# Pass-4 tensor-engine schedule (turn and projection of the mixed rows, hand-over to pass 5) and the batching of the scaled-y preparation on the vector engine

A Trainium2 kernel in raw Bass, reviewed for correctness before it was run.

## The reference

~~~python
import numpy as np
import jax
import jax.numpy as jnp
def _softmax(x, axis=-1):
    return jax.nn.softmax(x, axis=axis)
def _gelu(x):
    return jax.nn.gelu(x, approximate=True)
def _silu(x):
    return jax.nn.silu(x)
def _sigmoid(x):
    return jax.nn.sigmoid(x)
def _layernorm(x, axis=-1, eps=1e-05):
    m = jnp.mean(x, axis=axis, keepdims=True)
    v = jnp.var(x, axis=axis, keepdims=True)
    return (x - m) / jnp.sqrt(v + eps)
def _scatter_add(tgt, idx, src, axis=0):
    return tgt.at[idx].add(src)
def _segment_sum(src, seg, n):
    return jax.ops.segment_sum(src, seg, n)
kernel_name = 'mk_adj_resnorm_d4_adj_r2_037baf'
def setup_inputs(seed: int=0):
    np.random.seed(seed)
    _w = jnp.asarray
    def _rec_inputs():
        import jax
        import jax.numpy as jnp
        _gk = jax.random.key(seed)
        x = -0.000929 + 1 * jax.random.normal(jax.random.fold_in(_gk, 1), (4096, 128), jnp.float32)
        _a = jax.random.bernoulli(jax.random.fold_in(_gk, 2), 0.00390625, (4096, 4096))
        _a = jnp.logical_or(_a, jnp.swapaxes(_a, -1, -2))
        _a = jnp.logical_or(_a, jnp.eye(4096, dtype=bool))
        _af = _a.astype(jnp.float32)
        _af = _af * jax.random.uniform(jax.random.fold_in(_gk, 3), (4096, 4096), jnp.float32, 0.05, 5.41998)
        adj = _af
        return (x, adj)
    x, adj = _rec_inputs()
    def _L0_gnn_setup():
        import jax, jax.numpy as jnp
        import numpy as np
        IN_F, OUT_F = (128, 128)
        R, LEV, N = (2, 2, 4096)
        JD = (R - 1) * LEV + 1
        key = jax.random.key(seed)
        ks = jax.random.split(key, 7)
        x = jax.random.normal(ks[0], (N, IN_F), dtype=jnp.float32)
        d_list = jax.random.uniform(ks[1], (JD, N), dtype=jnp.float32)
        U = jax.random.normal(ks[2], (N, N), dtype=jnp.float32)
        Vt = jax.random.normal(ks[3], (N, N), dtype=jnp.float32)
        bound = float(np.sqrt(6.0 / (IN_F + OUT_F)))
        weight = jax.random.uniform(ks[4], (IN_F, OUT_F), dtype=jnp.float32, minval=-bound, maxval=bound)
        filt = jax.random.uniform(ks[5], (JD, N), dtype=jnp.float32, minval=0.9, maxval=1.1)
        bias = jnp.zeros((OUT_F,), dtype=jnp.float32)
        return {'x': x, 'd_list': d_list, 'U': U, 'Vt': Vt, 'weight': weight, 'filt': filt, 'bias': bias}
    _L0_gnn_all = _L0_gnn_setup()
    _L0_gnn_in = {k: v for k, v in _L0_gnn_all.items() if k in ('d_list', 'weight', 'filt', 'bias')}
    del _L0_gnn_all
    def _L1_gnn_setup():
        import jax, jax.numpy as jnp
        import numpy as np
        N = 4096
        H = 128
        key = jax.random.key(seed)
        k_x, k_A, k_W = jax.random.split(key, 3)
        x = jax.random.normal(k_x, (N, H), dtype=jnp.float32)
        A = jax.random.uniform(k_A, (N, N), dtype=jnp.float32)
        alpha = jnp.array([0.5], dtype=jnp.float32)
        bound = 1.0 / np.sqrt(H)
        W = jax.random.uniform(k_W, (H, H), dtype=jnp.float32, minval=-bound, maxval=bound)
        b = jnp.zeros((H,), dtype=jnp.float32)
        t = jnp.zeros((1,), dtype=jnp.float32)
        return {'t': t, 'x': x, 'A': A, 'alpha': alpha, 'W': W, 'b': b}
    _L1_gnn_all = _L1_gnn_setup()
    _L1_gnn_in = {k: v for k, v in _L1_gnn_all.items() if k in ('t', 'alpha', 'W', 'b')}
    del _L1_gnn_all
    def _L2_gnn_setup():
        import jax, jax.numpy as jnp
        import numpy as np
        def _lap_mul(A, x):
            d = 1.0 / jnp.sqrt(jnp.sum(A, axis=-1))
            return d[:, None] * (A @ (d[:, None] * x))
        key = jax.random.key(seed)
        k1, k2, k3, k4, k5, k6 = jax.random.split(key, 6)
        N, D_IN, D_OUT = (2048, 128, 128)
        x = jax.random.normal(k1, (N, D_IN), dtype=jnp.float32)
        A = jax.random.uniform(k2, (N, N), dtype=jnp.float32)
        s1 = 1.0 / np.sqrt(D_IN)
        W1 = jax.random.uniform(k3, (D_IN, D_OUT), minval=-s1, maxval=s1, dtype=jnp.float32)
        b1 = jax.random.uniform(k4, (D_OUT,), minval=-s1, maxval=s1, dtype=jnp.float32)
        W2 = jax.random.uniform(k5, (D_IN, D_OUT), minval=-s1, maxval=s1, dtype=jnp.float32)
        b2 = jax.random.uniform(k6, (D_OUT,), minval=-s1, maxval=s1, dtype=jnp.float32)
        return {'x': x, 'A': A, 'W1': W1, 'b1': b1, 'W2': W2, 'b2': b2, 'sigma': 1, 'k': 4}
    _L2_gnn_all = _L2_gnn_setup()
    _L2_gnn_in = {k: v for k, v in _L2_gnn_all.items() if k in ('W1', 'b1', 'W2', 'b2')}
    del _L2_gnn_all
    def _L3_gnn_setup():
        import jax, jax.numpy as jnp
        import numpy as np
        IN_DIM = 128
        OUT_DIM = 128
        N = 8192
        key = jax.random.key(seed)
        k_x, k_adj, k_w, k_b = jax.random.split(key, 4)
        x = jax.random.normal(k_x, (N, IN_DIM), dtype=jnp.float32)
        adj = jax.random.uniform(k_adj, (N, N), dtype=jnp.float32)
        bound = 1.0 / np.sqrt(2 * IN_DIM)
        W = jax.random.uniform(k_w, (OUT_DIM, 2 * IN_DIM), dtype=jnp.float32, minval=-bound, maxval=bound)
        b = jax.random.uniform(k_b, (OUT_DIM,), dtype=jnp.float32, minval=-bound, maxval=bound)
        return {'x': x, 'adj': adj, 'W': W, 'b': b}
    _L3_gnn_all = _L3_gnn_setup()
    _L3_gnn_in = {k: v for k, v in _L3_gnn_all.items() if k in ('W', 'b')}
    del _L3_gnn_all
    return {'x': x, 'adj': adj, 'L0_gnn_d_list': _L0_gnn_in['d_list'], 'L0_gnn_weight': _L0_gnn_in['weight'], 'L0_gnn_filt': _L0_gnn_in['filt'], 'L0_gnn_bias': _L0_gnn_in['bias'], 'L1_gnn_t': _L1_gnn_in['t'], 'L1_gnn_alpha': _L1_gnn_in['alpha'], 'L1_gnn_W': _L1_gnn_in['W'], 'L1_gnn_b': _L1_gnn_in['b'], 'L2_gnn_W1': _L2_gnn_in['W1'], 'L2_gnn_b1': _L2_gnn_in['b1'], 'L2_gnn_W2': _L2_gnn_in['W2'], 'L2_gnn_b2': _L2_gnn_in['b2'], 'L3_gnn_W': _L3_gnn_in['W'], 'L3_gnn_b': _L3_gnn_in['b']}
def reference(x, adj, L0_gnn_d_list, L0_gnn_weight, L0_gnn_filt, L0_gnn_bias, L1_gnn_t, L1_gnn_alpha, L1_gnn_W, L1_gnn_b, L2_gnn_W1, L2_gnn_b1, L2_gnn_W2, L2_gnn_b2, L3_gnn_W, L3_gnn_b):
    import jax
    import jax.numpy as jnp
    def _L0_gnn_ref(x, d_list, U, Vt, weight, filt, bias):
        import jax, jax.numpy as jnp
        import numpy as np
        IN_F, OUT_F = (128, 128)
        R, LEV, N = (2, 2, 4096)
        JD = (R - 1) * LEV + 1
        xw = x @ weight
        Vxw = Vt @ xw
        scale = jnp.sum(d_list * filt * d_list, axis=0)
        out = U @ (scale[:, None] * Vxw)
        return out + bias
    def _L1_gnn_ref(t, x, A, alpha, W, b):
        import jax, jax.numpy as jnp
        import numpy as np
        N = 4096
        H = 128
        a = alpha[0]
        A_prime = a * A
        diag = jnp.diagonal(A_prime) + (1.0 - a)
        A_prime = A_prime.at[jnp.arange(N), jnp.arange(N)].set(diag)
        out_degree = A_prime.sum(axis=1)
        inv_deg = jnp.where(out_degree == 0.0, 0.0, 1.0 / out_degree)
        x = inv_deg[:, None] * A_prime @ x
        x = x @ W.T + b
        return jax.nn.relu(x)
    def _L2_gnn_ref(x, A, W1, b1, W2, b2, sigma, k):
        import jax, jax.numpy as jnp
        import numpy as np
        def _lap_mul(A, x):
            d = 1.0 / jnp.sqrt(jnp.sum(A, axis=-1))
            return d[:, None] * (A @ (d[:, None] * x))
        z = _lap_mul(A, x) @ W1 + b1
        z = jax.nn.leaky_relu(z, negative_slope=0.1)
        sq = jnp.sum(z * z, axis=-1)
        d2 = sq[:, None] + sq[None, :] - 2.0 * (z @ z.T)
        d2 = jnp.maximum(d2, 0.0)
        S = jnp.sqrt(d2 + 1e-10)
        S = jnp.exp(-S / (2.0 * sigma))
        order = jnp.argsort(-S, axis=-1)
        ranks = jnp.argsort(order, axis=-1)
        S = jnp.where(ranks < k, S, 0.0)
        A2 = S + A
        out = _lap_mul(A2, x) @ W2 + b2
        return out
    def _L3_gnn_ref(x, adj, W, b):
        import jax, jax.numpy as jnp
        import numpy as np
        IN_DIM = 128
        OUT_DIM = 128
        N = 8192
        h_N = jnp.matmul(adj, x)
        h_cat = jnp.concatenate([x, h_N], axis=-1)
        out = jnp.maximum(jnp.einsum('nd,od->no', h_cat, W) + b, 0.0)
        return out
    x = _layernorm(x + _L0_gnn_ref(x, L0_gnn_d_list, adj, adj, L0_gnn_weight, L0_gnn_filt, L0_gnn_bias), axis=-1)
    x = _layernorm(x + _L1_gnn_ref(L1_gnn_t, x, adj, L1_gnn_alpha, L1_gnn_W, L1_gnn_b), axis=-1)
    x = _layernorm(x + _L2_gnn_ref(x, adj, L2_gnn_W1, L2_gnn_b1, L2_gnn_W2, L2_gnn_b2, 1, 4), axis=-1)
    x = _layernorm(x + _L3_gnn_ref(x, adj, L3_gnn_W, L3_gnn_b), axis=-1)
    return x
_drawn_inputs = setup_inputs
def setup_inputs(seed=0):
    import zlib
    import numpy as np
    out = dict(_drawn_inputs(seed))
    spreads = {'L0_gnn_bias': (0.0, 0.8), 'L1_gnn_b': (0.0, 0.1)}
    factors = {'L2_gnn_W1': 8.0, 'L2_gnn_b1': 8.0, 'L3_gnn_b': 8.0}
    for name, (base, spread) in spreads.items():
        noise = np.random.default_rng([zlib.crc32(name.encode()), seed]).standard_normal(out[name].shape)
        drawn = base * np.exp(spread * noise) if base else spread * noise
        out[name] = jnp.asarray(drawn.astype(out[name].dtype))
    for name, factor in factors.items():
        out[name] = (out[name] * factor).astype(out[name].dtype)
    return out
~~~

## The kernel before

This version passed the check below.

Parts that the change does not touch are left out, as marked.

~~~python
from contextlib import ExitStack
import concourse.bass as bass
from concourse import mybir
F32 = mybir.dt.float32
F16 = mybir.dt.float16
BF16 = mybir.dt.bfloat16
U32 = mybir.dt.uint32
ALU = mybir.AluOpType
ACT = mybir.ActivationFunctionType
AXX = mybir.AxisListType.X
P = 128
CHUNK = 512
TPC = CHUNK // P
KEPT = 7
UNIT = 5
LAG = 3
TOP = 4
LAST = 5
A_SCALE = 64.0
Z_SCALE = 16.0
Y_SCALE = {-1: 256.0, 0: 16.0, 1: 128.0, 2: 512.0, 3: 512.0, 4: 128.0}
OPERAND = [0, 1, 0, 1, 1, 0]
def gnn_kernel(nc, x, adj, d_list, w0, filt, bias0, alpha, w1, b1, wz, bz, w2, b2, w3, b3, out):
    N, D = x.shape
    JD = d_list.shape[0]
    KT = N // P
    NCH = N // CHUNK
    NAT_UNITS = KT // TPC
    UPC = (KT - KEPT) // UNIT
    assert D == P and UPC * UNIT + KEPT == KT and NCH % 2 == 0
    at_dram = nc.dram_tensor("at_scratch", [NCH, UPC, P, UNIT * 2 * CHUNK], F16).ap()
    x_dram = [None, nc.dram_tensor("x1_scratch", [N, D], F32).ap(), nc.dram_tensor("x2_scratch", [N, D], F32).ap(),
              nc.dram_tensor("x3_scratch", [N, D], F32).ap()]
    x_dram[0] = x
    y_dram = nc.dram_tensor("y_scratch", [N, D], F32).ap()
    with ExitStack() as ctx:
        def sb(name, shape, dt):
            return ctx.enter_context(nc.sbuf_tensor(name, shape, dt))
        def ps(name, shape, dt=F32):
            return ctx.enter_context(nc.psum_tensor(name, shape, dt))
        def sem(name):
            return ctx.enter_context(nc.semaphore(name))
# ... lines 43 to 54 left out
        near = [region[:, region_elems - (s + 1) * 2 * N:region_elems - s * 2 * N].bitcast(F32) for s in range(2)]
        y_all = near[0].rearrange("p (t f) -> p t f", t=KT)
        Y_SLOT = (region_elems - 2 * N) // slot_elems
        sqT = region[:, 0:N].bitcast(BF16)
# ... lines 59 to 84 left out
        dinv = sb("dinv", [P, KT], F32)
        dinv2 = inv_deg
        droot = sb("droot", [P, KT], F32)
        stats = sb("stats", [P, TPC, 6], F32)
# ... lines 89 to 97 left out
        S = sb("S", [P, KT, TOP], F32)
# ... lines 99 to 128 left out
        mix_ready = sem("mix_ready")
        x2_loaded, y_scaled, y_stored = sem("x2_loaded"), sem("y_scaled"), sem("y_stored")
        def nth(passes, p, c):
            return passes.index(p) * NCH + c + 1
        ALL = [0, 1, 2, 3, 4, 5]
        XT = [2, 3, 4, 5]
        XTS = [2, 4, 5]
        XIN = [1, 2, 4, 5]
        YOP = [0, 1, 2, "y", 4]
# ... lines 138 to 146 left out
        def rows(t, c):
            return t[bass.ds(c * CHUNK, CHUNK), :].rearrange("(t p) f -> p t f", p=P)
        def per_row(v, c):
            return v[:, bass.ds(c * TPC, TPC)].unsqueeze(2).to_broadcast([P, TPC, D])
        def over_tiles(v):
# ... lines 152 to 154 left out
        def _(sp):
            sp.dma_start(x0, x.rearrange("(t p) f -> p t f", p=P)).then_inc(x0_loaded, 16)
            def load_natural(c, par, m):
                for u in range(NAT_UNITS):
                    s = u % 4
                    if not (isinstance(c, int) and c == 0 and u < 4):
                        before = c * NAT_UNITS + (u - 4) + 1
                        sp.wait_ge(tr_done, before * TPC)
                        sp.nop(nofuse=True)
                        half = c * (NAT_UNITS // 2) + (u - 4) // 2 + 1
                        sp.wait_ge(rows_summed_dve if u % 2 == 0 else rows_summed_act, half)
                    sp.dma_start(nat[s], adj[bass.ds(c * CHUNK, CHUNK), u * CHUNK:(u + 1) * CHUNK]
                                 .rearrange("(t p) k -> p t k", p=P)).then_inc(nat_loaded[s], 16)
# ... lines 168 to 174 left out
            def stream(p):
                def units(c, par, m):
                    for u in range(UPC):
                        if p == 4 and isinstance(c, int) and c == 0 and u == Y_SLOT:
                            sp.wait_ge(y_stored, 16)
                            sp.wait_ge(yop_ready, nth(YOP, "y", NCH - 1))
# ... lines 181 to 190 left out
            sp.wait_ge(near_used, KT - 1)
            sp.dma_start(y_all, x_dram[2].rearrange("(t p) f -> p t f", p=P)).then_inc(x2_loaded, 16)
            sp.wait_ge(near_used, KT)
            stream(4)
            stream(5)
        @block.gpsimd
        def _(pool):
# ... lines 198 to 228 left out
            def residual_pass(p, source):
                if p > 1:
                    pool.wait_ge(xout_stored, 16 * nth(XIN, p, -1))
                each_chunk(pool, lambda c, par, m: load_xin(p, source, c, p == 1 and isinstance(c, int) and c == 0))
            residual_pass(1, x_dram[0])
            residual_pass(2, x_dram[1])
# ... lines 235 to 238 left out
            def gather_pass(c, par, m):
                pool.wait_ge(idx_ready, c + 1)
                for t in range(TPC):
                    if not (isinstance(c, int) and c == 0 and t < 2):
                        pool.wait_ge(gath_used, c * TPC + t - 1)
                    pool.nop(nofuse=True)
# ... lines 245 to 252 left out
        def act_epilogue(act, p, c, par):
            n = nth(ALL, p, c)
            if p in (2, 4, 5):
                act.wait_ge(xT_full, nth(XT, p, c))
                if not (p == 2 and isinstance(c, int) and c == 0):
                    act.wait_ge(nat_full, n - 1)
                    act.wait_ge(hT_ready, n - 1)
                nc.scalar.activation(xT[:, :], pxT[:, :], ACT.Copy,
                                     scale=one_alpha[:, 0:1] if p == 2 else 1.0).then_inc(xT_ready, 1)
            if p in (0, 1, 3, 5):
                act.wait_ge(acc_full, n)
                if not (p == 0 and isinstance(c, int) and c == 0):
                    act.wait_ge(nat_full, n - 1)
                nc.scalar.activation(hT[:, :], acc[par][:, :], ACT.Copy,
# ... lines 267 to 275 left out
        def _(act):
# ... lines 277 to 279 left out
            def split_high(c, par, m):
                for kt in range(KT):
# ... lines 282 to 285 left out
                    else:
                        u = (kt - KEPT) // UNIT
                        s = (par * UPC + u) % 2
                        if (kt - KEPT) % UNIT == 0 and not (isinstance(c, int) and c * UPC + u < 2):
                            before = c * UPC + u - 1
                            act.wait_ge(stage_used, before)
                            act.wait_ge(stage_stored[s], 16 * (m * UPC + (par * UPC + u) // 2))
                        dst = stage[s][:, (kt - KEPT) % UNIT, 0, :]
                    nc.scalar.activation(dst, pt[kt % 4][:, :], ACT.Copy, scale=A_SCALE).then_inc(high_done, 1)
                    if kt % 8 == 6:
                        u = kt // TPC
                        act.wait_ge(nat_loaded[u % 4], 16 * (c * 2 + u // 4 + 1))
                        if u == 1 and not (isinstance(c, int) and c < 2):
                            act.wait_ge(rows_closed, c - 1)
                        if not (isinstance(c, int) and c == 0 and u == 1):
                            act.wait_ge(rows_summed_act, c * (NAT_UNITS // 2) + u // 2)
                        for t in range(TPC):
# ... lines 303 to 306 left out
                        last.then_inc(rows_summed_act, 1)
                    if kt == 8 and not (isinstance(c, int) and c == 0):
                        act_epilogue(act, 0, c - 1, 1 - par)
            each_chunk(act, split_high)
# ... lines 311 to 318 left out
            def copy_near(i, par):
                if not (isinstance(i, int) and i < 2):
                    act.wait_ge(near_used, i - 1)
                for j in range(NCH):
# ... lines 323 to 335 left out
            nc.scalar.activation(droot[:, :], droot[:, :], ACT.Sqrt).then_inc(root_ready, 1)
            act.wait_ge(y_scaled, NCH)
            act.dma_start(y_dram.rearrange("(t p) f -> p t f", p=P), y_all).then_inc(y_stored, 16)
            for p in (4, 5):
                each_chunk(act, lambda c, par, m, p=p: act_epilogue(act, p, c, par))
            act.wait_ge(xout_stored, 16 * nth(XIN, 5, NCH - 1))
        @block.vector
        def _(dve):
# ... lines 344 to 350 left out
            def counted(kind, c, body):
                if isinstance(c, int) and c == 0:
                    start_of[kind] = count[0]
                else:
                    count[0] = c * steps_of[kind] + start_of[kind]
                before = count[0]
                body()
                if isinstance(c, int) and c == 0:
                    steps_of[kind] = count[0] - before
            def close(kind, chunks=NCH):
                count[0] = start_of[kind] + chunks * steps_of[kind]
            def split(p, src, c):
                k = 3 if p == "y" else p
                buf = yop[OPERAND[k + 1]]
                hi, lo = buf[:, 0, bass.ds(c * TPC, TPC), :], buf[:, 1, bass.ds(c * TPC, TPC), :]
                step(nc.vector.tensor_scalar(hi, src, Y_SCALE[k], None, ALU.mult))
                nc.vector.scalar_tensor_tensor(lo, src, Y_SCALE[k], hi, ALU.mult, ALU.subtract).then_inc(yop_ready, 1)
            def layernorm(p, c):
                for t in range(TPC):
# ... lines 370 to 376 left out
                step(nc.vector.reciprocal(rstd[:, :], std[:, :]))
                if not (p == 1 and isinstance(c, int) and c == 0):
                    dve.wait_ge(xout_stored, 16 * (nth(XIN, p, c) - 1))
                for t in range(TPC):
                    last = nc.vector.tensor_scalar(xout[:, t, :], t_nat[:, t, :], mv[:, t, 0:1], rstd[:, t:t + 1],
                                                   ALU.subtract, ALU.mult)
                last.then_inc(xout_ready, 1)
                dve.wait_ge(xout_ready, nth(XIN, p, c))
            def give_indices(c, par):
                nc.vector.tensor_copy(idx_chunk[par][:, :, :], idx[:, bass.ds(c * TPC, TPC), :]).then_inc(idx_ready, 1)
            def mix(c, tiles):
                for t in tiles:
# ... lines 389 to 391 left out
                    step(nc.vector.tensor_tensor(g[:, :, :], g[:, :, :], weight.unsqueeze(2).to_broadcast([P, TOP, D]),
                                                 ALU.mult))
                    nc.vector.tensor_reduce(mixed[:, t, :], g[:, :, :].rearrange("p r f -> p f r"), AXX, ALU.add
                                            ).then_inc(gath_used, 1)
# ... lines 396 to 398 left out
            def epilogue(p, c, par):
                n = nth(ALL, p, c)
                last_chunk = isinstance(c, int) and c == NCH - 1
                if p == 4 and not (isinstance(c, int) and c >= NCH - 2):
                    give_indices(c + 2, par)
                if p in (2, 4):
                    dve.wait_ge(xT_ready, nth(XTS, p, c))
                    dve.wait_ge(acc_full, n)
                    dve.wait_ge(nat_full, n - 1)
                    factor = alpha_acc[:, 0:1] if p == 2 else 1.0 / (A_SCALE * Y_SCALE[3])
                    nc.vector.scalar_tensor_tensor(hT[:, :], acc[par][:, :], factor, xT[:, :], ALU.mult,
                                                   ALU.add).then_inc(hT_ready, 1)
                if p == 4 and not last_chunk:
                    mix(c + 1, (0, 1))
                dve.wait_ge(nat_full, n)
                if p == 0:
                    nc.vector.tensor_tensor(t_nat[:, :, :], pnat[:, :, :], per_row(scale, c), ALU.mult).then_inc(nat_read, 1)
                    dve.wait_ge(nat_read, n)
                    split(0, t_nat[:, :, :], c)
                    return
                if p == 1:
                    dve.wait_ge(xin_loaded, 16 * nth(XIN, p, c))
                    nc.vector.tensor_tensor(t_nat[:, :, :], pnat[:, :, :], xin[:, :, :], ALU.add).then_inc(nat_read, 1)
                    dve.wait_ge(nat_read, n)
                    dve.sem_inc(xin_free, 1)
                    step(nc.vector.tensor_tensor(t_nat[:, :, :], t_nat[:, :, :], over_tiles(bias[1]), ALU.add))
                if p in (2, 3, 4):
                    factor = {2: inv_deg, 3: dinv, 4: dinv2}[p]
                    nc.vector.tensor_tensor(t_nat[:, :, :], pnat[:, :, :], per_row(factor, c), ALU.mult).then_inc(nat_read, 1)
                    dve.wait_ge(nat_read, n)
                    step(nc.vector.tensor_tensor(t_nat[:, :, :], t_nat[:, :, :], over_tiles(bias[p]), ALU.add))
                if p == 5:
                    nc.vector.tensor_tensor(t_nat[:, :, :], pnat[:, :, :], over_tiles(bias[5]), ALU.add).then_inc(nat_read, 1)
                    dve.wait_ge(nat_read, n)
                if p in (2, 4, 5):
                    dve.wait_ge(xin_loaded, 16 * nth(XIN, p, c))
                    if p == 4:
                        step(nc.vector.tensor_tensor(t_nat[:, :, :], t_nat[:, :, :], xin[:, :, :], ALU.add))
                    else:
                        step(nc.vector.scalar_tensor_tensor(t_nat[:, :, :], t_nat[:, :, :], 0.0, xin[:, :, :],
                                                            ALU.max, ALU.add))
                    dve.sem_inc(xin_free, 1)
                if p == 3:
                    if isinstance(c, int) and c == 0:
                        dve.wait_ge(xout_stored, 16 * nth(XIN, 2, NCH - 1))
                    else:
                        dve.wait_ge(xT_full, nth(XT, 3, c) - 1)
                    step(nc.vector.scalar_tensor_tensor(xout[:, :, :], t_nat[:, :, :], 0.1, t_nat[:, :, :],
                                                        ALU.mult, ALU.max))
                    dve.sem_inc(z_ready, 1)
                    step(nc.vector.tensor_tensor(xin[:, :, :], xout[:, :, :], xout[:, :, :], ALU.mult))
                    step(nc.vector.tensor_reduce(sq[:, bass.ds(c * TPC, TPC)], xin[:, :, :], AXX, ALU.add))
                    dve.wait_ge(xT_full, nth(XT, 3, c))
                    zh = zT[:, 0, bass.ds(c * CHUNK, CHUNK)]
                    step(nc.vector.tensor_scalar(zh, pxT[:, :], Z_SCALE, None, ALU.mult))
                    nc.vector.scalar_tensor_tensor(zT[:, 1, bass.ds(c * CHUNK, CHUNK)], pxT[:, :], Z_SCALE, zh,
                                                   ALU.mult, ALU.subtract).then_inc(zT_read, 1)
                    return
                layernorm(p, c)
                if p == 2:
                    step(nc.vector.tensor_tensor(t_nat[:, :, :], xout[:, :, :], per_row(dinv, c), ALU.mult))
                    split(2, t_nat[:, :, :], c)
                elif p != LAST:
                    split(p, xout[:, :, :], c)
                if p == 4 and not last_chunk:
                    mix(c + 1, (2, 3))
            dve.wait_ge(x0_loaded, 16)
            step(nc.vector.tensor_scalar(yop[0][:, 0, :, :], x0, Y_SCALE[-1], None, ALU.mult))
            nc.vector.scalar_tensor_tensor(yop[0][:, 1, :, :], x0, Y_SCALE[-1], yop[0][:, 0, :, :],
                                           ALU.mult, ALU.subtract).then_inc(y0_ready, 1)
            dve.wait_ge(par_loaded, 16 * PARAMS)
            rows_j = JD * KT
            step(nc.vector.tensor_tensor(hT[0:rows_j, P:2 * P], hT[0:rows_j, 0:P], hT[0:rows_j, P:2 * P], ALU.mult))
            step(nc.vector.tensor_tensor(hT[0:rows_j, 0:P], hT[0:rows_j, 0:P], hT[0:rows_j, P:2 * P], ALU.mult))
            dve.sem_inc(setup_dve, 1)
            dve.wait_ge(setup_pe, 1)
            nc.vector.tensor_copy(wT[:, :, :], pt[0][:, 0:3 * D].rearrange("p (w f) -> p w f", w=3)).then_inc(setup_dve, 1)
            dve.wait_ge(setup_pe, 2)
            nc.vector.tensor_reduce(scale[:, :], pt[1][:, 0:rows_j].rearrange("p (j t) -> p t j", j=JD), AXX,
                                    ALU.add).then_inc(setup_dve, 1)
            nc.vector.tensor_scalar(one_alpha[:, :], alpha_c[:, :], -1.0, 1.0, ALU.mult, ALU.add).then_inc(setup_dve, 1)
            nc.vector.tensor_scalar(alpha_acc[:, :], alpha_c[:, :], 1.0 / (A_SCALE * Y_SCALE[1]), None,
                                    ALU.mult).then_inc(setup_dve, 1)
            dve.wait_ge(setup_dve, SETUP_DVE)
            def split_low(c, par, m):
                for kt in range(KT):
                    g = c * KT + kt
                    dve.wait_ge(high_done, g + 1)
                    if kt < KEPT:
                        hi = kept[:, bass.ds(c, 1), kt, 0, :].rearrange("p c n -> p (c n)")
                        lo = kept[:, bass.ds(c, 1), kt, 1, :].rearrange("p c n -> p (c n)")
                    else:
                        s = (par * UPC + (kt - KEPT) // UNIT) % 2
                        hi, lo = (stage[s][:, (kt - KEPT) % UNIT, h, :] for h in range(2))
                    nc.vector.scalar_tensor_tensor(lo, pt[kt % 4][:, :], A_SCALE, hi, ALU.mult,
                                                   ALU.subtract).then_inc(low_done, 1)
                    if kt % 8 == 2:
                        u = kt // TPC
                        dve.wait_ge(nat_loaded[u % 4], 16 * (c * 2 + u // 4 + 1))
                        nc.vector.tensor_reduce(rs_part[par][:, u, :], nat[u % 4], AXX, ALU.add
                                                ).then_inc(rows_summed_dve, 1)
                    if kt == 16 and not (isinstance(c, int) and c == 0):
                        counted(0, c - 1, lambda: epilogue(0, c - 1, 1 - par))
                dve.wait_ge(rows_summed_dve, (c + 1) * (NAT_UNITS // 2))
                dve.wait_ge(rows_summed_act, (c + 1) * (NAT_UNITS // 2))
                nc.vector.tensor_reduce(rs[:, bass.ds(c * TPC, TPC)], rs_part[par][:, :, :].rearrange("p u t -> p t u"),
                                        AXX, ALU.add).then_inc(rows_closed, 1)
            each_chunk(dve, split_low)
            counted(0, NCH - 1, lambda: epilogue(0, NCH - 1, 1))
            close(0)
            dve.wait_ge(rows_closed, NCH)
            dve.sem_inc(deg_ready, 1)
            step(nc.vector.tensor_scalar(inv_deg[:, :], rs[:, :], alpha_c[:, 0:1], one_alpha[:, 0:1], ALU.mult, ALU.add))
            step(nc.vector.tensor_scalar(zero_deg[:, :], inv_deg[:, :], 0.0, None, ALU.is_equal))
            step(nc.vector.tensor_tensor(inv_deg[:, :], inv_deg[:, :], zero_deg[:, :], ALU.add))
            step(nc.vector.reciprocal(inv_deg[:, :], inv_deg[:, :]))
            step(nc.vector.tensor_scalar(zero_deg[:, :], zero_deg[:, :], -1.0, 1.0, ALU.mult, ALU.add))
            step(nc.vector.tensor_tensor(inv_deg[:, :], inv_deg[:, :], zero_deg[:, :], ALU.mult))
            dve.wait_ge(root_ready, 1)
            step(nc.vector.reciprocal(dinv[:, :], droot[:, :]))
            def epilogues(p):
                each_chunk(dve, lambda c, par, m: counted(p, c, lambda: epilogue(p, c, par)))
                close(p)
            epilogues(1)
            epilogues(2)
            epilogues(3)
            dve.wait_ge(acc_full, nth(ALL, 3, NCH - 1))
            step(nc.vector.memset(sqT.bitcast(F32), 0.0))
            step(nc.vector.tensor_copy(ident16, ident[:, :]))
            step(nc.vector.tensor_scalar(sq_rest[:, :], sq[:, :], -0.5 * Z_SCALE * Z_SCALE, None, ALU.mult))
            for k in range(3):
                step(nc.vector.tensor_copy(sq_parts[:, :, k], sq_rest[:, :]))
                if k < 2:
                    step(nc.vector.tensor_tensor(sq_rest[:, :], sq_rest[:, :], sq_parts[:, :, k], ALU.subtract))
            dve.sem_inc(sq_ready, 1)
            def search(i, par):
                def body():
                    dve.wait_ge(near_copied, i * NCH + NCH)
                    dve.nop(nofuse=True)
                    step(nc.vector.max(top8[par][:, :], near[par]))
                    dve.nop(nofuse=True)
                    nc.vector.max_index(idx8[par][:, :], top8[par][:, :], near[par]).then_inc(near_used, 1)
                    dve.wait_ge(near_used, i + 1)
                    nc.vector.tensor_copy(S[:, bass.ds(i, 1), :].rearrange("p i k -> p (i k)"), top8[par][:, 0:TOP])
                    step(nc.vector.tensor_copy(idx[:, bass.ds(i, 1), :].rearrange("p i k -> p (i k)"),
                                               idx8[par][:, 0:TOP]))
                counted("search", i, body)
            search(0, 0)
            search(1, 1)
            with dve.Fori(1, KT // 2) as pair:
                search(pair * 2, 0)
                search(pair * 2 + 1, 1)
            close("search", KT)
            step(nc.vector.scalar_tensor_tensor(S[:, :, :], S[:, :, :], -2.0 / (Z_SCALE * Z_SCALE),
                                                sq[:, :].unsqueeze(2).to_broadcast([P, KT, TOP]), ALU.mult, ALU.add))
            step(nc.vector.tensor_scalar(S[:, :, :], S[:, :, :], 0.0, None, ALU.max))
            dve.sem_inc(d2_ready, 1)
            dve.wait_ge(S_ready, 2)
            step(nc.vector.tensor_reduce(droot[:, :], S[:, :, :], AXX, ALU.add))
            step(nc.vector.tensor_tensor(droot[:, :], droot[:, :], rs[:, :], ALU.add))
            dve.sem_inc(deg_ready, 1)
            dve.wait_ge(root_ready, 2)
            step(nc.vector.reciprocal(dinv2[:, :], droot[:, :]))
            dve.wait_ge(x2_loaded, 16)
            for c in range(NCH):
                y = y_all[:, c * TPC:(c + 1) * TPC, :]
                nc.vector.tensor_tensor(y, y, per_row(dinv2, c), ALU.mult).then_inc(y_scaled, 1)
                dve.wait_ge(y_scaled, c + 1)
                split("y", y, c)
            dve.wait_ge(late_loaded, 16 * LATE_PARAMS)
            give_indices(0, 0)
            give_indices(1, 1)
            mix(0, (0, 1, 2, 3))
            each_chunk(dve, lambda c, par, m: counted(4, c, lambda: epilogue(4, c, par)), peel_last=True)
            epilogues(5)
        def first(c):
            return isinstance(c, int) and c == 0
        def pe_turn(pe, p, c):
            if p == 3:
                pe.wait_ge(z_ready, c + 1)
                src = xout
            elif p == 4:
                pe.wait_ge(mix_ready, c + 1)
                src = mixed
            else:
                pe.wait_ge(xin_loaded, 16 * nth(XIN, p, c))
                src = xin
            if not first(c):
                if p == 3:
                    pe.wait_ge(zT_read, c)
                else:
                    pe.wait_ge(xT_ready, nth(XTS, p, c) - 1)
            elif p == 3:
                pe.wait_ge(xT_ready, nth(XTS, 2, NCH - 1))
            elif p == 4:
                pe.wait_ge(zT_read, NCH)
            elif p == 5:
                pe.wait_ge(xT_ready, nth(XTS, 4, NCH - 1))
            for t in range(TPC):
                last = nc.tensor.transpose(pxT[:, t * P:(t + 1) * P], src[:, t, :], ident[:, :])
            last.then_inc(xT_full, 1)
        def pe_project(pe, p, c):
            n = nth(ALL, p, c)
            pe.wait_ge(hT_ready, n)
            if p == 5:
                pe.wait_ge(xT_ready, nth(XTS, 5, c))
            if not (p == 0 and first(c)):
                pe.wait_ge(nat_read, n - 1)
            for t in range(TPC):
                h = hT[:, t * P:(t + 1) * P]
                if p == 1:
                    last = nc.tensor.transpose(pnat[:, t, :], h, ident[:, :])
                elif p == 5:
                    nc.tensor.matmul(pnat[:, t, :], xT[:, t * P:(t + 1) * P], wT[:, 1, :], start=True, stop=False)
                    last = nc.tensor.matmul(pnat[:, t, :], h, wT[:, 2, :], start=False, stop=True)
                else:
                    w = {0: w0_sb[:, :], 2: wT[:, 0, :], 3: wz_sb[:, :], 4: w2_sb[:, :]}[p]
                    last = nc.tensor.matmul(pnat[:, t, :], h, w, start=True, stop=True)
            last.then_inc(nat_full, 1)
        TURN_AT = {2: 2, 3: 20, 5: 2}
        MIX_TURN_AT = 26
        PROJECT_AT = {0: 8, 1: 4, 2: 10, 3: 3, 4: 4, 5: 10}
        def pe_epilogue_at(pe, kt, p, c):
            if TURN_AT.get(p) == kt:
                pe_turn(pe, p, c)
            if PROJECT_AT[p] == kt:
                pe_project(pe, p, c)
        def pe_epilogue(pe, p, c):
            for kt in range(KT):
                pe_epilogue_at(pe, kt, p, c)
        def products(p, par, kt, high, low):
            y = yop[OPERAND[p]]
            nc.tensor.matmul(acc[par][:, :], y[:, 0, kt, :], high, start=(kt == 0), stop=False)
            nc.tensor.matmul(acc[par][:, :], y[:, 0, kt, :], low, start=False, stop=False)
            return nc.tensor.matmul(acc[par][:, :], y[:, 1, kt, :], high, start=False, stop=(kt == KT - 1))
        @block.tensor
        def _(pe):
            pe.wait_ge(ident_made, 3)
            pe.wait_ge(par_loaded, 16 * PARAMS)
            for k in range(3):
                last = nc.tensor.transpose(pt[0][:, k * D:(k + 1) * D], t_nat[:, k, :], ident[:, :])
            last.then_inc(setup_pe, 1)
            pe.wait_ge(setup_dve, 1)
            rows_j = JD * KT
            nc.tensor.transpose(pt[1][:, 0:rows_j], hT[0:rows_j, 0:P], ident[0:rows_j, 0:rows_j]).then_inc(setup_pe, 1)
            pe.wait_ge(setup_dve, SETUP_DVE)
            pe.wait_ge(y0_ready, 1)
            def transposing_chunk(c, par, m):
                def products_of(kt):
                    pe.wait_ge(low_done, c * KT + kt + 1)
                    if kt < KEPT:
                        hi, lo = (kept[:, bass.ds(c, 1), kt, h, :].rearrange("p c n -> p (c n)") for h in range(2))
                    else:
                        s = (par * UPC + (kt - KEPT) // UNIT) % 2
                        hi, lo = (stage[s][:, (kt - KEPT) % UNIT, h, :] for h in range(2))
                    if kt == 0 and not (isinstance(c, int) and c < 2):
                        pe.wait_ge(hT_ready, c - 1)
                    last = products(0, par, kt, hi, lo)
                    if kt == KT - 1:
                        last.then_inc(acc_full, 1)
                    if kt >= KEPT and (kt - KEPT) % UNIT == UNIT - 1:
                        pe.wait_ge(acc_full, c + 1) if kt == KT - 1 else None
                        if kt == KT - 1:
                            pe.sem_inc(stage_used, 1)
                        else:
                            last.then_inc(stage_used, 1)
                for kt in range(KT):
                    u = kt // TPC
                    if kt % TPC == 0:
                        pe.wait_ge(nat_loaded[u % 4], 16 * (c * 2 + u // 4 + 1))
                    if not (first(c) and kt < 4):
                        pe.wait_ge(low_done, c * KT + kt - 3)
                    for t in range(TPC):
                        last = nc.tensor.transpose(pt[kt % 4][:, t * P:(t + 1) * P],
                                                   nat[u % 4][:, t, (kt % TPC) * P:(kt % TPC + 1) * P], ident[:, :])
                    last.then_inc(tr_done, 1)
                    if not first(c):
                        pe_epilogue_at(pe, kt, 0, c - 1)
                    if kt >= LAG:
                        products_of(kt - LAG)
                for kt in range(KT - LAG, KT):
                    products_of(kt)
            each_chunk(pe, transposing_chunk)
            def product_pass(p, before):
                source = "y" if p == 4 else p - 1
                def chunk(c, par, m):
                    n = nth(ALL, p, c)
                    pe.wait_ge(hT_ready, n - 2)
                    for kt in range(KT):
                        if first(c) and kt % TPC == 0:
                            pe.wait_ge(yop_ready, nth(YOP, source, kt // TPC))
                        if kt < KEPT:
                            hi, lo = (kept[:, bass.ds(c, 1), kt, h, :].rearrange("p c n -> p (c n)") for h in range(2))
                        else:
                            u = (kt - KEPT) // UNIT
                            if (kt - KEPT) % UNIT == 0:
                                pe.wait_ge(unit_loaded[u], 16 * ((p - 1) * NCH + c + 1))
                            hi, lo = (ring[u][:, (kt - KEPT) % UNIT, h, :] for h in range(2))
                        last = products(p, par, kt, hi, lo)
                        if kt == KT - 1:
                            last.then_inc(acc_full, 1)
                            pe.wait_ge(acc_full, n)
                            pe.sem_inc(unit_used, 1)
                        elif kt >= KEPT and (kt - KEPT) % UNIT == UNIT - 1:
                            last.then_inc(unit_used, 1)
                        if p == 4 and kt == MIX_TURN_AT:
                            pe_turn(pe, 4, c)
                        if not first(c):
                            pe_epilogue_at(pe, kt, p, c - 1)
                        elif before is not None:
                            pe_epilogue_at(pe, kt, before, NCH - 1)
                each_chunk(pe, chunk)
            product_pass(1, 0)
            product_pass(2, 1)
            product_pass(3, 2)
            pe_epilogue(pe, 3, NCH - 1)
            pe.wait_ge(sq_ready, 1)
            pe.wait_ge(hT_ready, nth(ALL, 3, NCH - 1))
            for c in range(NCH):
                if c >= 2:
                    pe.wait_ge(sqT_ready, c - 1)
                for t in range(TPC):
                    last = nc.tensor.transpose(sq_bank(c)[:, t * P:(t + 1) * P], sq_parts[:, c * TPC + t, :], ident16)
                last.then_inc(sqT_full, 1)
            pe.wait_ge(sqT_ready, NCH)
            pe.wait_ge(zT_read, NCH)
            def closeness(i):
                zh, zl = (zT[:, h, bass.ds(i * P, P)] for h in range(2))
                for j in range(NCH):
                    cols = slice(j * CHUNK, (j + 1) * CHUNK)
                    if not (first(i) and j < 4):
                        pe.wait_ge(near_copied, i * NCH + j - 3)
                    nc.tensor.matmul(pt[j % 4][:, :], zh, zT[:, 0, cols], start=True, stop=False)
                    nc.tensor.matmul(pt[j % 4][:, :], zh, zT[:, 1, cols], start=False, stop=False)
                    nc.tensor.matmul(pt[j % 4][:, :], zl, zT[:, 0, cols], start=False, stop=False)
                    nc.tensor.matmul(pt[j % 4][:, :], ones3[:, :], sqT[:, cols], start=False, stop=True
                                     ).then_inc(near_full, 1)
            closeness(0)
            with pe.Fori(1, KT) as i:
                closeness(i)
            pe.wait_ge(late_loaded, 16 * LATE_PARAMS)
            product_pass(4, None)
            product_pass(5, 4)
            pe_epilogue(pe, 5, NCH - 1)
PARAMS = 10
LATE_PARAMS = 3
SETUP_DVE = 5
_INS = ["x", "adj", "L0_gnn_d_list", "L0_gnn_weight", "L0_gnn_filt", "L0_gnn_bias", "L1_gnn_alpha", "L1_gnn_W",
        "L1_gnn_b", "L2_gnn_W1", "L2_gnn_b1", "L2_gnn_W2", "L2_gnn_b2", "L3_gnn_W", "L3_gnn_b"]
def kernel(**inputs):
    import numpy as np
    import concourse.bacc as bacc
    from concourse.bass_utils import run_bass_kernel_spmd
    nc = bacc.Bacc("TRN2", target_bir_lowering=False, num_devices=1, dynamic_dma_scratch_size=4096)
    arrays, args = {}, []
    for name in _INS:
        a = np.ascontiguousarray(inputs[name])
        arrays[f"in_{name}"] = a
        args.append(nc.dram_tensor(f"in_{name}", a.shape, mybir.dt.from_np(a.dtype), kind="ExternalInput").ap())
    out = nc.dram_tensor("out_x", inputs["x"].shape, F32, kind="ExternalOutput").ap()
    gnn_kernel(nc, *args, out)
    r = run_bass_kernel_spmd(nc, [arrays], core_ids=[0])
    return r.results[0]["out_x"]
~~~

## The change

In pass 4 the tensor engine should not stall on the gathered mix. The turn and the projection of chunk c-1 now both run late in chunk c's product stream, at kt 18 and 24. The last chunk's pair is placed at kt 12 and 16 of pass 5's first chunk, ahead of the operand tiles that depend on it. The scaling of y is also issued in two batches of four multiplies followed by four splits, so that the vector engine does not wait after each multiply.

~~~diff
--- before.py
+++ after.py
@@ -559,13 +559,15 @@
             dve.sem_inc(deg_ready, 1)
             dve.wait_ge(root_ready, 2)
             step(nc.vector.reciprocal(dinv2[:, :], droot[:, :]))
             dve.wait_ge(x2_loaded, 16)
-            for c in range(NCH):
-                y = y_all[:, c * TPC:(c + 1) * TPC, :]
-                nc.vector.tensor_tensor(y, y, per_row(dinv2, c), ALU.mult).then_inc(y_scaled, 1)
-                dve.wait_ge(y_scaled, c + 1)
-                split("y", y, c)
+            for half in (range(0, NCH // 2), range(NCH // 2, NCH)):
+                for c in half:
+                    y = y_all[:, c * TPC:(c + 1) * TPC, :]
+                    nc.vector.tensor_tensor(y, y, per_row(dinv2, c), ALU.mult).then_inc(y_scaled, 1)
+                for c in half:
+                    dve.wait_ge(y_scaled, c + 1)
+                    split("y", y_all[:, c * TPC:(c + 1) * TPC, :], c)
             dve.wait_ge(late_loaded, 16 * LATE_PARAMS)
             give_indices(0, 0)
             give_indices(1, 1)
             mix(0, (0, 1, 2, 3))
@@ -614,11 +616,11 @@
                 else:
                     w = {0: w0_sb[:, :], 2: wT[:, 0, :], 3: wz_sb[:, :], 4: w2_sb[:, :]}[p]
                     last = nc.tensor.matmul(pnat[:, t, :], h, w, start=True, stop=True)
             last.then_inc(nat_full, 1)
-        TURN_AT = {2: 2, 3: 20, 5: 2}
-        MIX_TURN_AT = 26
-        PROJECT_AT = {0: 8, 1: 4, 2: 10, 3: 3, 4: 4, 5: 10}
+        TURN_AT = {2: 2, 3: 20, 4: 18, 5: 2}
+        PROJECT_AT = {0: 8, 1: 4, 2: 10, 3: 3, 4: 24, 5: 10}
+        LAST_MIX_AT = (12, 16)
         def pe_epilogue_at(pe, kt, p, c):
             if TURN_AT.get(p) == kt:
                 pe_turn(pe, p, c)
             if PROJECT_AT[p] == kt:
@@ -700,12 +702,15 @@
                             pe.wait_ge(acc_full, n)
                             pe.sem_inc(unit_used, 1)
                         elif kt >= KEPT and (kt - KEPT) % UNIT == UNIT - 1:
                             last.then_inc(unit_used, 1)
-                        if p == 4 and kt == MIX_TURN_AT:
-                            pe_turn(pe, 4, c)
                         if not first(c):
                             pe_epilogue_at(pe, kt, p, c - 1)
+                        elif before == 4:
+                            if kt == LAST_MIX_AT[0]:
+                                pe_turn(pe, 4, NCH - 1)
+                            if kt == LAST_MIX_AT[1]:
+                                pe_project(pe, 4, NCH - 1)
                         elif before is not None:
                             pe_epilogue_at(pe, kt, before, NCH - 1)
                 each_chunk(pe, chunk)
             product_pass(1, 0)
~~~

## The check

The check is the build for the chip, then a run in the instruction-level simulator with its race detector on. The run must end, and the outputs must be finite and agree with the reference within bounds. The ways it can end:

A. it passes
B. a data race: two accesses to the same memory (SBUF, PSUM or DRAM) that nothing orders, a PSUM bank conflict among them
C. a semaphore race: a wait that different increments can meet, or an increment or clear that is not ordered with a wait and can change what the wait sees
D. deadlock or hang: instructions wait on each other for ever, whether the build finds the cycle, the simulator stops, or the run times out
E. NaN or inf turns up in an output or on the way
F. wrong values: finite, but they differ from the reference by more than the check allows
G. a read of memory that was never written or still holds another tile's data, or an access out of bounds
H. the build refuses the kernel: no space, an operand or instruction that the hardware rules do not allow, or a check of the builder such as low-precision accumulation
I. the chip stops the program with an error

## The review, before the run

Constants: N=4096, KT=32, NCH=8, TPC=4, UPC=5.

**Tensor-engine order, deadlock.** The sequence turn(c), project(c), turn(c+1) is the same as before. Only its place among the products moves, so a cycle needs a product that waits on a turn or projection now issued later. Products wait on three things.
- `pe.wait_ge(hT_ready, n - 2)`: chunk c needs hT of chunk c-2. `pe_project(4, c-2)` already waited for that at kt 24 of chunk c-1. In pass 5 chunk 0, n-2 = 39, which is (4,6), projected at kt 24 of pass 4's last chunk. In chunk 1 it is 40, which is (4,7), projected at kt 16 of chunk 0.
- `yop_ready` in pass 5 chunk 0: kt 24 needs `split(4, 6)` and kt 28 needs `split(4, 7)`. Their projections sit at pass 4 chunk 7 kt 24 and pass 5 chunk 0 kt 16, both earlier in program order. This is the tightest dependency, and it closes with 16 < 28.
- - `unit_loaded`: this depends on `unit_used`, in pass 4 also on `near_used`, and, at `Y_SLOT`, on the y preparation. None of these needs a turn of pass 4 that is issued later than the product that waits.

**Every chunk served once.** Chunks 0 to 6 go through `pe_epilogue_at(pe, kt, p, c - 1)` with `TURN_AT[4]`=18 and `PROJECT_AT[4]`=24. Chunk 7 goes through the `before == 4` branch, and the `elif` keeps the generic call from repeating it. Pass 4 chunk 0 has `before` None, so nothing is issued. At c=1, `first(c-1)` holds and the turn takes the `zT_read, NCH` wait. `mix_ready` is waited at 1 to 8.

**mixed.** `mix(c+1, (0, 1))` comes after `dve.wait_ge(xT_ready, nth(XTS, p, c))`. That implies the turn of chunk c has read all four tiles, through `xT_full` and the scalar copy. The later turn only delays this.

**pxT, xT, hT, pnat.** The turn waits for `xT_ready` of the previous chunk. The scalar copy waits for `nat_full` and `hT_ready` n-1. The DVE writes hT after `nat_full` n-1. The projection waits for `nat_read` n-1. `turn(5,0)` at chunk 1 kt 2 waits for `xT_ready` of (4,7). All still hold.

**acc banks.** The DVE reads chunk c-1's bank while products fill the other one. That bank is rewritten only in chunk c+1, behind `hT_ready` n-2. No shared PSUM bank is left unordered.

**hT_ready's mixed producers.** The DVE increments in pass 4 and ScalarE in pass 5. ScalarE's first pass-5 increment follows `act.wait_ge(hT_ready, n - 1)` with n-1=40, so it cannot stand in for the DVE's increment.

**y preparation.** Multiplies touch disjoint chunks of `y_all`, and each increments `y_scaled` once, for 8 in total. Split c waits for c+1. The increments come from one in-order engine, so value c+1 proves that multiply c ended even if four are already counted. `low_done` relies on the same property. Second-half multiplies do not touch chunks that outstanding splits read. ScalarE's store still waits for `y_scaled` 8; it may overlap splits 4 to 7, but both only read. SP still waits for `y_stored` 16 and `yop_ready` 32 before reusing the ring slot. The eight `step` calls are unchanged, so the DVE's own count stays right.

**yop buffers.** The y splits fill `yop[1]` after all pass-3 products are done. `split(4)` fills `yop[0]`, last read by the `closeness` matmuls through `zT`.

**Gather, residual and index traffic.** The DVE's epilogue order is untouched: `give_indices(c+2)`, hT, half mix, layernorm, half mix. Pool sees the same order of `gath_used`, `xin_free` and `idx_ready`. Pass 5's xin loads need pass 4's last store, which depends on kt 16 of chunk 0; the first consumer is kt 2 of chunk 1.

**Shapes, numerics, build.** Operands, scales, matmul flags and accumulation order are unchanged. The new symbolic `c - 1` argument is already used for passes 2, 3 and 5. No use of `MIX_TURN_AT` remains in the visible code.

Least trust: the hand-over in pass 5 chunk 0, where turn, projection, layernorm and split of (4,7) must complete for kt 28. Part of the layernorm and the scalar epilogue is not shown, but their order is unchanged.

A 91%, B 2%, C 2%, D 3%, E 0.3%, F 0.8%, G 0.4%, H 0.4%, I 0.1%.

Forecast: A

## The result

The version passed the check.

## Which parts matter

Each of these was run through the same check:

- the change without its part at lines 563 to 567 (from `for c in range(NCH):`) of the kernel before: passed the check

## Why

The tensor engine moves the turn and projection of pass 4 without changing their order relative to each other. Before, turn(c) came at kt 26 of chunk c and project(c) at kt 4 of chunk c+1. After, both come in chunk c+1, at kt 18 and 24, or at kt 12 and 16 of pass 5's chunk 0 for chunk 7. The sequence turn(c), project(c), turn(c+1) survives, so the waits on single buffers (`pxT`, `xT`, `hT`, `pnat`) still meet the same increments. What could stop progress is a product that waits for a step now issued after it.

**Accumulator reuse.** `pe.wait_ge(hT_ready, n - 2)` heads each chunk. Pass 5 chunk 0 has n = 41 and needs 39, which is chunk 6 of pass 4. Its projection stands at kt 24 of pass 4's last chunk, earlier in tensor order, and already waited for `hT_ready` 39. Chunk 1 needs 40, which project(4, 7) awaited at kt 16 of chunk 0. Had the turn slipped one chunk further, the head wait would have come before the turn that feeds its increment, and the engine would have stopped there.

**Hand-over to pass 5.** At kt 28 of chunk 0, `pe.wait_ge(yop_ready, nth(YOP, source, kt // TPC))` asks for 40, given by the vector engine's `split(4, 7)`. That split lies behind `dve.wait_ge(nat_full, n)` with n = 40, which project(4, 7) raises at kt 16. The holder therefore precedes the waiter. A projection at kt 28 would follow the wait at the head of that same trip: the tensor engine would wait for the split, and the split for a projection not yet issued. By code order the general table's kt 24 would also be in time; it leaves less room. Neither placement was run.

**Turn of the last chunk.** At kt 12 it waits `mix_ready` 8. The last half mix, `mix(c + 1, (2, 3))` in epilogue(4, 6), needs `nat_full` 39, raised by the projection at kt 24 of the previous chunk. This too is earlier.

**mixed.** The vector engine overwrites `mixed` for c+1 only after `dve.wait_ge(xT_ready, nth(XTS, p, c))`. The scalar copy behind that increment waited for `xT_full`, so all four transposes of chunk c had read it.

**Each chunk once.** Chunks 0 to 6 use the generic call; `elif before == 4` serves chunk 7 and keeps the generic call from repeating it. A separate `if` for chunk 7 with the generic call still made would have issued the pair twice, the second time with its waits on `xT_ready` and `hT_ready` already met, adding `xT_full` and `nat_full` counts that no wait allows for.

**y preparation.** Four multiplies write disjoint slices, each adding one to `y_scaled` from one in-order engine, so c+1 proves multiply c ended. Waiting for c instead would have left the first split of each batch unordered with its own multiply. The store waits for 8 and only reads `y_all`. The ring slot is refilled after `y_stored` 16 and `yop_ready` 32, so all splits are done.

The run without the batching, with the new tensor schedule kept, also passed. So the schedule passes without the batching. The reverse combination, batching with the old schedule, was not run. The runs do not show whether either part saves time, nor how much slack the hand-over has. The increment of `mix_ready` and some epilogue lines are left out, so those links rest on the passing run.

## On a chip

The simulator pass leaves open the real timing, and so whether the new schedule removes any stall; nothing shown measures it. For the multiplies issued without a wait between them, the Trainium skill's page "VectorE: DVE Perf Modes" ties its known hang to an instruction whose two SBUF inputs start in different quadrants, and the full-height [P, ...] operands in the code suggest that case does not arise.

## The review in hindsight

The forecast was right. The step that decided it was placing each holder before its waiter in tensor-engine order: "Products wait on three things", followed by the counts 39 and 40 for `hT_ready` and "16 < 28" for `yop_ready`. That turned a rescheduling into three comparisons.

One link was passed over quickly. "`mix_ready` is waited at 1 to 8" counts the waits but does not trace the last one: the turn at kt 12 of pass 5 needs the second half mix of chunk 7, which the vector engine reaches only after `nat_full` 39. The visible epilogue order shows that this holds, apart from the increment itself, so the conclusion was not affected.

The argument for `y_scaled`, that in-order increments from one engine let a wait for c+1 prove multiply c even when the count is already higher, agrees with the race detector's silence.

## What to carry to other kernels

When work is moved within one engine's stream, list every wait that stands between its old and new place, and follow each to its producer on the other engines. For progress, check that each producer, and each producer behind the moved work's own waits, still depends only on steps issued earlier in that stream; then check the buffers the moved work reads and writes. Give special care to the last trip handed to the next loop: count its semaphore values and check that the special branch replaces the general one. When several producers are batched before their consumers, check that they write disjoint data, that they raise one semaphore in order from one engine, and that each consumer waits for its own producer's count.
